# A change to a kernel

A Trainium2 kernel in raw Bass. Each change is traced through the code before it is run; then its result is given, and at the end why.

## The inputs

The reference program's inputs, by name, type and shape:

~~~text
L0_attn_x: float32 [4, 1024, 128]
L0_attn_Wqkv_w: float32 [384, 128]
L0_attn_Wqkv_b: float32 [384]
L0_attn_gn_w: float32 [128]
L0_attn_gn_b: float32 [128]
L0_attn_out_w: float32 [128, 128]
L0_attn_out_b: float32 [128]
L0_ffn_router_w: float32 [16, 128]
L0_ffn_bias: float32 [16]
L0_ffn_gate_w: float32 [16, 128, 128]
L0_ffn_up_w: float32 [16, 128, 128]
L0_ffn_down_w: float32 [16, 128, 128]
L0_ffn_sh_gate_w: float32 [128, 256]
L0_ffn_sh_up_w: float32 [128, 256]
L0_ffn_sh_down_w: float32 [256, 128]
~~~

## The kernel

This version passes the check below. Parts that the changes do not touch are left out, as marked.

~~~python
from contextlib import ExitStack
import concourse.bass as bass
from concourse import mybir
F32 = mybir.dt.float32
F32R = mybir.dt.float32r
ALU = mybir.AluOpType
ACT = mybir.ActivationFunctionType
AX = mybir.AxisListType
P = 128
HEAD = 4
EPS = 1e-5
GROUPS, PER_GROUP = 4, 4
TOP_GROUPS, TOP_K = 2, 4
ROUTED_SCALE = 2.5
SHARED = 2
BLOCK = 512
TILES = BLOCK // P
NEAR_ZERO = 2.0 ** -24
TAKEN = -2.0 ** 126
FIRSTS = (3.0e38, 2.5e38, 2.0e38, 1.5e38)
def macaron_kernel(nc, x, Wqkv_w, Wqkv_b, gn_w, gn_b, out_w, out_b, router_w, bias,
                   gate_w, up_w, down_w, sh_gate_w, sh_up_w, sh_down_w, out):
    BATCH, SEQ, D = x.shape
    E = router_w.shape[0]
    UNITS = SHARED + E
    PAIR = 2 * UNITS
    BT = SEQ // P
    NBLK = BATCH * SEQ // BLOCK
    STEPS = 2 * NBLK
    PAIRS = STEPS // 2
    LAST = PAIRS - 1
    ATT0, ATT1 = 2, BATCH + 2
    LAG = 4
    TS = 2
    SLOTS = 4
    ESEM = 4
    CSEM = 2
    SPREAD = 4
    WARM, FILL = 13, 2
    ROUTE_OPS = 22
    CONSTS = 10
    IDENT_AT = 4
    SQUARE = 32
    ATT_OPS = 18
    ATT_ACT = 9
    ATT_PE = 10
# ... lines 47 to 50 left out
    with ctx:
        def sb(name, shape, dt=F32):
            return ctx.enter_context(nc.sbuf_tensor(name, shape, dt))
        def pb(name):
            return ctx.enter_context(nc.psum_tensor(name, [P, 512], F32))
        def sem(name):
            return ctx.enter_context(nc.semaphore(name))
        X = sb("X", [P, BATCH * BT, P])
        W_in = sb("W_in", [P, UNITS, 3, P])
        W_hi = sb("W_hi", [P, UNITS, 3, P], F32R)
        W_lo = sb("W_lo", [P, UNITS, 3, P], F32R)
        XT = sb("XT", [P, BLOCK])
        XT_hi = sb("XT_hi", [P, 2, BLOCK], F32R)
        XT_lo = sb("XT_lo", [P, 2, BLOCK], F32R)
        S = sb("S", [P, 2, BLOCK])
        T = sb("T", [P, TS, BLOCK])
        A = sb("A", [P, SLOTS, BLOCK])
        A_hi = sb("A_hi", [P, SLOTS, BLOCK], F32R)
        A_lo = sb("A_lo", [P, SLOTS, BLOCK], F32R)
        CB = sb("CB", [P, E, BLOCK])
        YT = sb("YT", [P, BLOCK])
        YB = sb("YB", [P, BLOCK])
        YP = sb("YP", [P, TILES, P])
        XB = sb("XB", [P, BLOCK])
        CTB = sb("CTB", [P, E * TILES])
# ... lines 76 to 81 left out
        XN = sb("XN", [P, TILES, P])
# ... lines 83 to 97 left out
        CT = XB[0:E * TILES, 0:P]
        ones = sb("ones", [P, P])
        ident = sb("ident", [P, P])
        warm = sb("warm", [P, 1])
        half = sb("half", [P, BT])
        before = sb("before", [P, TILES, GROUPS, GROUPS])
        blk1 = sb("blk1", [P, P])
        blkm = sb("blkm", [P, P])
        R_in = sb("R_in", [E, P])
        RT = sb("RT", [P, E])
        ebias = sb("ebias", [P, E])
        Wq = sb("Wq", [P, P + 1])
        Wk_in = sb("Wk_in", [P, P])
        Wv_in = sb("Wv_in", [P, P])
        Wo_in = sb("Wo_in", [P, P])
        WkT = sb("WkT", [P, P])
        WvT = sb("WvT", [P, P])
        WoT = sb("WoT", [P, P])
        bk = sb("bk", [P, 1])
        bvb = sb("bvb", [P, P])
        bob = sb("bob", [P, P])
        gw = sb("gw", [P, 1])
        gb = sb("gb", [P, 1])
        ast = sb("ast", [P, BT, 6])
        adiff = sb("adiff", [P, BT])
        asq = sb("asq", [P, BT])
        anmean = sb("anmean", [P, BT])
        avar = sb("avar", [P, BT])
        arstd = sb("arstd", [P, BT])
        ashift = sb("ashift", [P, BT])
        XA = sb("XA", [P, BT, P + 1])
        XAT = sb("XAT", [P, BT, P])
        GS = sb("GS", [P, P + 1])
        s_row = sb("s_row", [P, P])
        nmu = sb("nmu", [P, 1])
        P1 = sb("P1", [P, P])
        rv = sb("rv", [P, P])
        Gn = sb("Gn", [P, P])
        Gc = sb("Gc", [P, P + 1])
        Mf = sb("Mf", [P, P])
        Mm = sb("Mm", [P, P])
        AT = sb("AT", [P, P + 1])
        Am = sb("Am", [P, P])
        quad = sb("quad", [P, P])
        chvar = sb("chvar", [P, 1])
        chmean = sb("chmean", [P, 1])
        dev = sb("dev", [P, 1])
        dev2 = sb("dev2", [P, 1])
        gvar = sb("gvar", [P, 1])
        dmean = sb("dmean", [P, 1])
        grstd = sb("grstd", [P, 1])
        gsc1 = sb("gsc1", [P, 1])
        zb = sb("zb", [P, P])
        ATs = sb("ATs", [P, P])
        Bm = P1
        XAB = W_in[:, 0:3, :, :].rearrange("p u i d -> p (u i d)")[:, 0:BT * P]
        brow = Mf
        gateP = [pb("gateP0"), pb("gateP1")]
        upP = [pb("upP0"), pb("upP1")]
        yP = pb("yP")
        prepP = pb("prepP")
        backP = pb("backP")
        attP = pb("attP")
        combT = nc.dram_tensor("combT", [STEPS, E, BLOCK], F32, kind="Internal").ap()
        x_rows = nc.dram_tensor("x_rows", [STEPS, BLOCK, P], F32, kind="Internal").ap()
        y_rows = nc.dram_tensor("y_rows", [STEPS, BLOCK, P], F32, kind="Internal").ap()
        xa_rows = nc.dram_tensor("xa_rows", [BATCH, SEQ, P], F32, kind="Internal").ap()
# ... lines 165 to 170 left out
        setup_psum, setup_sb = sem("setup_psum"), sem("setup_sb")
        gate_done, up_done, down_done = sem("gate_done"), sem("up_done"), sem("down_done")
        silu_done, mul_done = sem("silu_done"), sem("mul_done")
        gate_weighted = sem("gate_weighted")
        high_done, low_done = sem("high_done"), sem("low_done")
        y_copied, y_turned, x_updated = sem("y_copied"), sem("y_turned"), sem("x_updated")
        y_stored, y_in, rows_stored, rows_in = sem("y_stored"), sem("y_in"), sem("rows_stored"), sem("rows_in")
        stats_seq, rstd_ready, xn_ready = sem("stats_seq"), sem("rstd_ready"), sem("xn_ready")
        xt_done, xt_hi_ready, xt_lo_ready = sem("xt_done"), sem("xt_hi_ready"), sem("xt_lo_ready")
        xt_ready = sem("xt_ready")
        logits_done, silu_route, route_seq = sem("logits_done"), sem("silu_route"), sem("route_seq")
        norm_seq = sem("norm_seq")
        row_added = sem("row_added")
        ct_done, ct_ready, ct_stored = sem("ct_done"), sem("ct_ready"), sem("ct_stored")
        spread_done = sem("spread_done")
        cb_in = [sem(f"cb_in{i}") for i in range(E // CSEM)]
        stored = sem("stored")
        up_half, mul_half, high_half, low_half = sem("up_half"), sem("mul_half"), sem("high_half"), sem("low_half")
        y_half, y_back_half, x_half = sem("y_half"), sem("y_back_half"), sem("x_half")
        att_seq = sem("att_seq")
        att_pow = sem("att_pow")
# ... lines 192 to 200 left out
        HALVES = (slice(0, BLOCK // 2), slice(BLOCK // 2, BLOCK))
        def unit_at(step, w):
            if isinstance(step, int) and step == STEPS - 1:
                return (w + SHARED) % UNITS
            return w
        def gate_left(step, w):
            unit = unit_at(step, w)
            if unit < SHARED or (isinstance(step, int) and step == 0 and w < SHARED + SPREAD):
                return silu_done, UNITS * step + w + 1
            return gate_weighted, E * step + unit - SHARED + 1
        def weights_stored(t):
            return 16 * min(t + 1, 2) + 64 * max(t - 1, 0)
        @block.sync
        def _(sp):
            sp.dma_start(X[:, 0:TILES, :], x_v[0][:, 0:TILES, :]).then_inc(x_first, 16)
            sp.dma_start(R_in[:, :], router_w).then_inc(router_in, 16)
            sp.dma_start(ebias[:, :], bias.unsqueeze(0).broadcast_to([P, E])).then_inc(ebias_in, 16)
            sp.dma_start(X[:, TILES:BT, :], x_v[0][:, TILES:BT, :]).then_inc(x_second, 16)
            for i, w in enumerate((sh_gate_w, sh_up_w)):
                sp.dma_start(W_in[:, 0:SHARED, i, :],
# ... lines 221 to 223 left out
            for g in range(E // ESEM):
                for i, w in enumerate((gate_w, up_w, down_w)):
                    sp.dma_start(W_in[:, SHARED + g * ESEM:SHARED + (g + 1) * ESEM, i, :],
                                 w[g * ESEM:(g + 1) * ESEM].rearrange("e k m -> k e m")
                                 ).then_inc(w_in[1 + g], 16)
            sp.dma_start(X[:, BT:2 * BT, :], x_v[1]).then_inc(x_third, 16)
            small = ((Wq[:, 0:P], Wqkv_w[0:P]),
                        (Wq[:, P:P + 1], Wqkv_b[0:P].unsqueeze(1)),
# ... lines 232 to 239 left out
            def spread_weights(t):
                sp.wait_ge(ct_ready, t + 1)
                if t < 2:
                    sp.dma_start(combT[t].rearrange("e (j p) -> (e j) p", p=P),
                                 CT).then_inc(ct_stored, 16)
                else:
                    squares = combT[t].rearrange("e (j a c) -> a (e j) c", j=TILES, c=SQUARE)
                    for a in range(P // SQUARE):
                        sp.dma_start(squares[a].rearrange("(m r) c -> r m c", r=SQUARE),
                                     CTB[a * SQUARE:(a + 1) * SQUARE, :].rearrange("r (m c) -> r m c", c=SQUARE)
                                     ).then_inc(ct_stored, 16)
            def load_weights(t):
                sp.wait_ge(ct_stored, weights_stored(t))
                for g in range(SPREAD // CSEM if t == 0 else 0, E // CSEM):
                    if t > 0:
                        sp.wait_ge(gate_weighted, E * (t - 1) + (g + 1) * CSEM)
                    src = combT[t:t + 1, g * CSEM:(g + 1) * CSEM, :]
                    sp.dma_start(CB[:, g * CSEM:(g + 1) * CSEM, :],
                                 src.broadcast_to([P, CSEM, BLOCK])).then_inc(cb_in[g], 16)
            def turn_output(t):
                sp.wait_ge(y_turned, t + 1)
                squares = y_rows[t].rearrange("(m c) (b r) -> b c m r", c=SQUARE, r=SQUARE)
                for b in range(P // SQUARE):
                    sp.dma_start(squares[b], YB[b * SQUARE:(b + 1) * SQUARE, :]
                                 .rearrange("c (m r) -> c m r", r=SQUARE)).then_inc(y_stored, 16)
                sp.wait_ge(y_stored, 64 * (t + 1))
                if t > 0:
                    sp.wait_ge(x_updated, t)
                sp.dma_start(YP[:, :, :], y_rows[t].rearrange("(j p) d -> p j d", p=P)).then_inc(y_in, 16)
            def store_rows(t):
                sp.wait_ge(xn_ready, 2 * (t + 1))
                sp.dma_start(x_rows[t].rearrange("(j p) d -> p j d", p=P),
                             XN[:, :, :]).then_inc(rows_stored, 16)
            def load_squares(t):
                sp.wait_ge(rows_stored, 16 * (t - 2))
                sp.wait_ge(xt_ready, t)
                squares = x_rows[t].rearrange("(m c) (b r) -> b c m r", c=SQUARE, r=SQUARE)
                for b in range(P // SQUARE):
                    sp.dma_start(XB[b * SQUARE:(b + 1) * SQUARE, :].rearrange("c (m r) -> c m r", r=SQUARE),
                                 squares[b]).then_inc(rows_in, 16)
            def store_attention_rows(b):
                sp.wait_ge(xa_ready, b + 1)
                sp.dma_start(xa_rows[b].rearrange("(j p) d -> p j d", p=P),
                             XA[:, :, 0:P]).then_inc(xa_stored, 16)
            def load_attention_squares(b):
                sp.wait_ge(xa_stored, 16 * (b + 1))
                if b == 0:
                    sp.wait_ge(w_lo_done, UNITS)
                else:
                    sp.wait_ge(xat_ready, 2 * b)
                squares = xa_rows[b].rearrange("(m c) (b r) -> b c m r", c=SQUARE, r=SQUARE)
                for i in range(P // SQUARE):
                    sp.dma_start(XAB[i * SQUARE:(i + 1) * SQUARE, :].rearrange("c (m r) -> c m r", r=SQUARE),
                                 squares[i]).then_inc(xa_in, 16)
            def store(t):
                sp.wait_ge(x_updated, t + 1)
                blk = t - NBLK
                sp.dma_start(out_v[blk // 2, blk % 2],
                             X[:, blk * TILES:(blk + 1) * TILES, :]).then_inc(stored, 16)
# ... lines 299 to 330 left out
        def _(pool):
            def split_low(unit):
                pool.wait_ge(w_hi_done, unit + 1)
                pool.tensor_tensor(W_lo[:, unit, :, :], W_in[:, unit, :, :],
                                   W_hi[:, unit, :, :].bitcast(F32),
                                   ALU.subtract).then_inc(w_lo_done, 1)
            def split_activations(n, slot):
                pool.wait_ge(high_done, n + 1)
                pool.tensor_tensor(A_lo[:, slot, :], A[:, slot, :], A_hi[:, slot, :].bitcast(F32),
                                   ALU.subtract).then_inc(low_done, 1)
            def step_rstd(t):
                pool.wait_ge(stats_seq, 4 * (t + 1))
                if isinstance(t, int) and t == 0:
                    pool.tensor_tensor(rstd[:, :], vareps[:, :], half[:, 0:TILES],
                                       ALU.pow).then_inc(rstd_ready, 2)
                    return
                pool.tensor_tensor(rstd[:, :], vareps[:, :], half[:, 0:TILES],
                                   ALU.pow).then_inc(rstd_ready, 1)
                pool.wait_ge(rstd_ready, 2 * t + 1)
                pool.tensor_tensor(shift[:, :], nmean[:, :], rstd[:, :], ALU.mult).then_inc(rstd_ready, 1)
            def residual(t, blk):
                pool.wait_ge(y_in, 16 * (t + 1))
                xb = X[:, blk * TILES:(blk + 1) * TILES, :]
                pool.tensor_tensor(xb, xb, YP[:, :, :], ALU.add).then_inc(x_updated, 1)
            def next_low(t, q):
                pool.wait_ge(xt_hi_ready, t + 1)
                pool.tensor_tensor(XT_lo[:, q, :], XT[:, :], XT_hi[:, q, :].bitcast(F32),
                                   ALU.subtract).then_inc(xt_lo_ready, 1)
            pool.memset(ident[:, :], 0.0).then_inc(const_seq, 1)
            pool.memset(half[:, :], -0.5).then_inc(const_seq, 1)
# ... lines 361 to 379 left out
            step_rstd(0)
            SPLIT_AT = {4: 10, 5: 11, 7: 12, 8: 13, 9: 14, 10: 15, 11: 16, 12: 17}
            def pair(p, first, attention, last):
                n = PAIR * p
                for u in range(PAIR):
                    w, s = u % UNITS, u // UNITS
                    early = first and s == 0
                    if early and u in SPLIT_AT:
                        split_low(SPLIT_AT[u])
                    if first and u == 24:
                        pool.memset(XA[:, :, :], 1.0)
                    if w == (14 if early else 3) and not last:
                        step_rstd(2 * p + s + 2)
                    if w == 13 and not early:
                        residual(2 * p + s - 1, 2 * ((p - 1 + s) % BATCH) + (1 - s))
                    if w == 2 and not early and not (last and s == 1):
                        next_low(2 * p + s + 1, (s + 1) % 2)
                    if attention and u == 4:
                        pool.wait_ge(att_seq, ATT_OPS * (p - ATT0) + 6)
                        pool.tensor_tensor(arstd[:, :], avar[:, :], half[:, :],
                                           ALU.pow).then_inc(att_pow, 1)
                        pool.wait_ge(att_pow, 3 * (p - ATT0) + 1)
                        pool.tensor_tensor(ashift[:, :], anmean[:, :], arstd[:, :],
                                           ALU.mult).then_inc(att_pow, 1)
                    if attention and u == 28:
# ... lines 405 to 431 left out
        def _(pe):
            def product(dst, hi_w, lo_w, hi_x, lo_x, start, stop, low_of_step_0=False):
                pe.matmul(dst, hi_w, hi_x, start=start, stop=False)
                pe.matmul(dst, lo_w, hi_x, start=False, stop=False)
                if low_of_step_0:
                    pe.wait_ge(xt_lo_ready, 1)
                return pe.matmul(dst, hi_w, lo_x, start=False, stop=stop)
            def down(n, u, t):
                w = u % UNITS
                unit = unit_at(t, w)
                if w == 0 and not (isinstance(t, int) and t == 0):
                    pe.wait_ge(y_copied, t)
                if u == PAIR - 1 and isinstance(t, int) and t == STEPS - 1:
                    pe.wait_ge(low_half, 2)
                else:
                    pe.wait_ge(low_done, n + u + 1)
                product(yP[:, :], W_hi[:, unit, 2, :], W_lo[:, unit, 2, :], A_hi[:, u % SLOTS, :],
                        A_lo[:, u % SLOTS, :], w == 0, w == UNITS - 1).then_inc(down_done, 1)
            def transpose_next(t):
                pe.wait_ge(xn_ready, 2 * (t + 1))
                if isinstance(t, int) and t == 1:
                    pe.wait_ge(gate_weighted, 2)
                for j in range(TILES):
                    mm = pe.transpose(prepP[:, j * P:(j + 1) * P], XN[:, j, :], ident[:, :])
                mm.then_inc(xt_done, 1)
            def logits(t):
                pe.wait_ge(xt_ready, t + 1)
                if t >= 1:
                    pe.wait_ge(route_seq, ROUTE_OPS * (t - 1) + 2)
                b = (t - 1) // 2 - ATT0
                if t % 2 and 0 < b <= BATCH:
                    pe.wait_ge(attended, 2 * b + 2)
                for j in range(TILES):
                    mm = pe.matmul(backP[:, j * E:(j + 1) * E], XT[:, j * P:(j + 1) * P], RT[:, :],
                                   start=True, stop=True)
                mm.then_inc(logits_done, 1)
            def transpose_weights(t):
                pe.wait_ge(route_seq, ROUTE_OPS * (t + 1))
                if isinstance(t, int) and t == 0:
                    pe.wait_ge(mul_done, 1)
                pe.transpose((upP[0], attP)[t][:, 0:P], comb[:, :], ident[:, :]).then_inc(ct_done, 1)
            def attention_stage(u, b):
                v = ATT_OPS * b
                if u == 9:
                    pe.wait_ge(xa_ready, b + 1)
                    for j in range(BT):
                        mm = pe.matmul(attP[:, 0:P + 1], XA[:, j, 0:P], XA[:, j, :],
                                       start=(j == 0), stop=(j == BT - 1))
                    mm.then_inc(att_pe, 1)
                if u == 14:
                    pe.wait_ge(att_act, ATT_ACT * b + 3)
                    pe.matmul(attP[:, 0:P], GS[:, 0:P], WvT[:, :], start=True, stop=True)
                    pe.matmul(attP[:, P:2 * P], s_row[:, :], WvT[:, :], start=True, stop=True)
                    pe.matmul(attP[:, 2 * P:3 * P], s_row[:, :], ident[:, :],
                              start=True, stop=True).then_inc(att_pe, 1)
                if u == 17:
                    pe.wait_ge(att_seq, v + 10)
                    pe.matmul(attP[:, 0:P], WkT[:, :], P1[:, :], start=True, stop=True).then_inc(att_pe, 1)
                if u == 19:
                    pe.wait_ge(att_seq, v + 12)
                    pe.matmul(attP[:, 0:P + 1], Mm[:, :], Wq[:, :], start=True, stop=True)
                    pe.matmul(attP[:, 2 * P:3 * P], Wq[:, 0:P], Mm[:, :],
                              start=True, stop=True).then_inc(att_pe, 1)
                if u == 21:
                    pe.wait_ge(att_act, ATT_ACT * b + 5)
                    pe.matmul(attP[:, 0:P + 1], Am[:, :], Gc[:, :], start=True, stop=True).then_inc(att_pe, 1)
                if u == 23:
                    pe.wait_ge(att_seq, v + 14)
                    pe.matmul(attP[:, 2 * P:2 * P + 1], blkm[:, :], chmean[:, :],
                              start=True, stop=True).then_inc(att_pe, 1)
                if u == 26:
                    pe.wait_ge(att_seq, v + 16)
                    pe.matmul(attP[:, 3 * P:3 * P + 1], blkm[:, :], dev2[:, :],
                              start=True, stop=True).then_inc(att_pe, 1)
                if u == 30:
                    pe.wait_ge(att_act, ATT_ACT * b + 8)
                    pe.matmul(attP[:, 0:P], ATs[:, :], WoT[:, :], start=True, stop=True)
                    pe.matmul(attP[:, P:2 * P], zb[:, :], WoT[:, :], start=True, stop=True).then_inc(att_pe, 1)
                if u == 33:
                    pe.wait_ge(att_act, ATT_ACT * b + 9)
# ... lines 512 to 519 left out
            def spread(e):
                for j in range(TILES):
                    c = e * TILES + j
                    mm = pe.transpose(first_weights[e][:, j * P:(j + 1) * P],
                                      comb[:, c:c + 1].broadcast_to([P, P]), ident[:, :])
                mm.then_inc(spread_done, 1)
            def keep_busy(count):
                for _ in range(count):
                    pe.matmul(yP[:, 0:P], ones[:, :], ones[:, :], start=True, stop=True)
            def first_units():
                def one(dst, u, i):
                    return product(dst[:, :], W_hi[:, u, i, :], W_lo[:, u, i, :], XT_hi[:, 0, :],
                                   XT_lo[:, 0, :], True, True, u == 0 and i == 0)
                def gate(u):
                    pe.wait_ge(w_lo_done, u + 1)
                    if u == 0:
                        pe.wait_ge(xt_hi_ready, 1)
                    if u >= 2:
                        pe.wait_ge(silu_done, u - 1)
                    one(gateP[u % 2], u, 0).then_inc(gate_done, 1)
                def up(u):
                    one(first_up[u], u, 1).then_inc(up_done, 1)
# ... lines 542 to 635 left out
        def _(act):
            def split_high(unit):
                if unit == 0:
                    act.wait_ge(w_in[0], 48)
                if unit >= SHARED and (unit - SHARED) % ESEM == 0:
                    act.wait_ge(w_in[1 + (unit - SHARED) // ESEM], 48)
                act.copy(W_hi[:, unit, :, :], W_in[:, unit, :, :]).then_inc(w_hi_done, 1)
            def copy_y(t):
                act.wait_ge(down_done, UNITS * (t + 1))
                if isinstance(t, int) and t == STEPS - 1:
                    act.wait_ge(y_turned, t)
                    for h in range(2):
                        cols = HALVES[h]
                        act.copy(YT[:, cols], yP[:, cols]).then_inc(y_half, 1)
                    return
                if t > 0:
                    act.wait_ge(y_turned, t)
                act.activation(YT[:, :], yP[:, :], ACT.Identity, scale=0.5).then_inc(y_copied, 1)
            def normalise(t, blk, part):
                act.wait_ge(rstd_ready, 2 * (t + 1))
                if t == 3:
                    act.wait_ge(xt_done, t)
                elif t > 3:
                    act.wait_ge(rows_stored, 16 * (t - 3))
                for j in range(part * TILES // 2, (part + 1) * TILES // 2):
                    ins = act.activation(XN[:, j, :], X[:, bass.ds(blk * TILES + j, 1), :]
                                         .rearrange("p o d -> p (o d)"), ACT.Identity,
                                         scale=rstd[:, j:j + 1], bias=shift[:, j:j + 1])
                ins.then_inc(xn_ready, 1)
            def next_full(t):
                act.wait_ge(xt_done, t + 1)
                if not (isinstance(t, int) and t == 0):
                    act.wait_ge(xt_lo_ready, t)
                act.copy(XT[:, :], prepP[:, :]).then_inc(xt_ready, 1)
            def next_high(t, q):
                act.wait_ge(xt_ready, t + 1)
                act.copy(XT_hi[:, q, :], XT[:, :]).then_inc(xt_hi_ready, 1)
            def route_silu(t):
                act.wait_ge(route_seq, ROUTE_OPS * t + 2)
                act.activation(sil[:, :, :], lg[:, :, :], ACT.Silu).then_inc(silu_route, 1)
            def copy_weights(t):
                act.wait_ge(ct_done, t + 1)
                if not (isinstance(t, int) and t == 0):
                    act.wait_ge(ct_stored, 16 * t)
                act.copy(CT, (upP[0], attP)[t][0:E * TILES, 0:P]).then_inc(ct_ready, 1)
            def attention_stage(u, b):
# ... lines 682 to 699 left out
                if u == 20:
                    act.wait_ge(att_pe, ATT_PE * b + 4)
                    act.copy(AT[:, :], attP[:, 0:P + 1]).then_inc(att_act, 1)
                    act.copy(Am[:, :], attP[:, 2 * P:3 * P]).then_inc(att_act, 1)
                if u == 29:
                    act.wait_ge(att_pow, 3 * b + 3)
# ... lines 706 to 711 left out
                if u == 31:
                    act.wait_ge(att_pe, ATT_PE * b + 8)
                    act.copy(Bm[:, :], attP[:, 0:P]).then_inc(att_act, 1)
            def round_high(n, v, filled):
                if isinstance(n, int) and n + v + 1 == PAIR * PAIRS:
                    act.wait_ge(down_done, n + v + 1 - SLOTS)
                    for h, cols in enumerate(HALVES):
                        act.wait_ge(mul_half, h + 1)
                        act.copy(A_hi[:, v % SLOTS, cols], A[:, v % SLOTS, cols]).then_inc(high_half, 1)
                    return
                act.wait_ge(mul_done, n + v + 1)
                if filled:
                    act.wait_ge(down_done, n + v + 1 - SLOTS)
                act.copy(A_hi[:, v % SLOTS, :], A[:, v % SLOTS, :]).then_inc(high_done, 1)
            HIGH_AT = {0: (3,), 1: (4, 5), 3: (6, 7, 8, 9), 4: (10,), 5: (11,), 7: (12,), 8: (13,),
                       9: (14,), 10: (15,), 11: (16,), 12: (17,)}
            def pair(p, first, attention, last):
                n, t0 = PAIR * p, 2 * p
                for u in range(PAIR + (LAG + 1 if last else 0)):
# ... lines 731 to 737 left out
                                act.wait_ge(mul_done, n + u - 1)
                            dst = S[:, u % 2, :]
                        elif first and u < SHARED + SPREAD:
                            if u >= SHARED + 2:
                                act.wait_ge(mul_done, u - 1)
                            dst = T[:, u % TS, :]
                        else:
                            dst = gateP[u % 2][:, :]
                        act.activation(dst, gateP[u % 2][:, :], ACT.Silu).then_inc(silu_done, 1)
                    if first:
                        for unit in HIGH_AT.get(u, ()):
                            split_high(unit)
                    if first and u == 20:
                        act.wait_ge(setup_psum, 2)
                        for i, matrix in enumerate((WkT, WvT, WoT)):
                            act.copy(matrix[:, :], attP[:, i * P:(i + 1) * P]).then_inc(setup_sb, 1)
                    if first and u in (3, 4):
                        round_high(n, 2 * u - 6, False)
                        if u == 3:
                            copy_weights(0)
                            round_high(n, 1, False)
                        normalise(1, 1, u - 3)
                        if u == 4:
                            round_high(n, 3, False)
                    elif u <= PAIR and not (first and u < 5):
                        round_high(n, u - 1, not (first and u - 1 < SLOTS))
                    early = first and s == 0
                    if not (last and s >= 1):
                        if first and u in (6, UNITS):
                            next_full(s + 1)
                        if w == (6 if early else 1):
                            next_high(t0 + s + 1, (s + 1) % 2)
                        if w == (9 if early else 3):
                            route_silu(t0 + s + 1)
                        if early and w == 17:
                            copy_weights(1)
                    if w in ((15, 16) if early else (9,)) and not last:
                        for part in (w - 15,) if early else (0, 1):
                            normalise(t0 + s + 2, 2 * ((p + 1) % BATCH) + s, part)
                    if attention:
                        attention_stage(u, p - ATT0)
            act.wait_ge(const_seq, 2)
            act.activation(warm[:, :], half[:, 0:1], ACT.Silu)
            act.wait_ge(setup_psum, 1)
            act.copy(RT[:, :], attP[:, 3 * P:3 * P + E]).then_inc(setup_sb, 1)
            for unit in range(SHARED):
                split_high(unit)
# ... lines 785 to 796 left out
        def _(dve):
            def merge_stats(seq, base, halves, nmean_out, var_out, tmp):
                dve.wait_ge(seq, base + 1)
                dve.tensor_tensor(tmp[:, 0, :], halves[:, :, 1], halves[:, :, 4], ALU.add)
                dve.tensor_tensor(tmp[:, 1, :], halves[:, :, 1], halves[:, :, 4], ALU.subtract)
                dve.tensor_tensor(tmp[:, 2, :], halves[:, :, 2], halves[:, :, 5], ALU.add).then_inc(seq, 1)
                dve.wait_ge(seq, base + 2)
                dve.tensor_scalar(nmean_out, tmp[:, 0, :], -0.5, None, ALU.mult)
                dve.scalar_tensor_tensor(tmp[:, 3, :], tmp[:, 1, :], 0.25, tmp[:, 1, :], ALU.mult, ALU.mult)
                dve.tensor_scalar(tmp[:, 4, :], tmp[:, 2, :], 1.0 / P, EPS, ALU.mult,
                                  ALU.add).then_inc(seq, 1)
                dve.wait_ge(seq, base + 3)
                dve.tensor_tensor(var_out, tmp[:, 3, :], tmp[:, 4, :], ALU.add).then_inc(seq, 1)
            def merge_in_psum(v):
# ... lines 811 to 814 left out
                both = ast[:, :, :].rearrange("p j (h c) -> p j c h", h=2)[:, :, 1:3, :]
                dve.tensor_reduce(sums, both, AX.X, ALU.add).then_inc(att_seq, 1)
                dve.wait_ge(att_seq, v + 2)
                for dst in (adiff[:, :], diffp):
                    ins = dve.scalar_tensor_tensor(dst, means, 2.0, sums[:, :, 0], ALU.mult, ALU.subtract)
                ins.then_inc(att_seq, 1)
                dve.tensor_scalar(anmean[:, :], sums[:, :, 0], -0.5, None, ALU.mult)
                dve.tensor_scalar(within, sums[:, :, 1], 1.0 / P, EPS, ALU.mult,
# ... lines 823 to 828 left out
            def rows(t, blk):
                for j in range(TILES):
                    ins = dve.bn_stats(bst[:, j, :], X[:, bass.ds(blk * TILES + j, 1), :]
                                       .rearrange("p o d -> p (o d)"))
                ins.then_inc(stats_seq, 1)
            def stats_in_psum(t, bank):
                base = 4 * t
# ... lines 836 to 838 left out
                dve.wait_ge(stats_seq, base + 1)
                dve.tensor_reduce(sums, both, AX.X, ALU.add).then_inc(stats_seq, 1)
                dve.wait_ge(stats_seq, base + 2)
                for dst in (parts[:, 0, :], diffp):
# ... lines 843 to 850 left out
            def stats(t):
                merge_stats(stats_seq, 4 * t, bst, nmean[:, :], vareps[:, :], parts)
            def next_stats(t):
                if isinstance(t, int) and t == 3:
                    dve.wait_ge(xt_ready, t)
                stats_in_psum(t, prepP[:, FREE_AT:FREE_AT + 4 * TILES])
            G16 = TILES * GROUPS
            comb_v = comb[:, 0:E * TILES].rearrange("p (e j) -> p j e", j=TILES)
            def scratch(i, width=E):
                at = TILES * (E * (i + 1))
                return prepP[:, at:at + TILES * width].rearrange("p (t e) -> p t e", t=TILES)
            rcl, score, selp, eqp, picked, wsel = (scratch(i) for i in range(6))
            gscp = scratch(6, GROUPS)
            grank = prepP[:, TILES * (7 * E + GROUPS):TILES * (7 * E + 2 * GROUPS)]
            wsump = prepP[:, TILES * (7 * E + 2 * GROUPS):TILES * (7 * E + 2 * GROUPS + 1)]
            FREE_AT = TILES * (7 * E + 2 * GROUPS + 1)
            def route(t, part):
                base = ROUTE_OPS * t
                sel4 = sel[:, :, :].rearrange("p t (g i) -> p (t g) i", i=PER_GROUP)
                selp4 = selp.rearrange("p t (g i) -> p (t g) i", i=PER_GROUP)
                if part == 0:
                    dve.wait_ge(logits_done, t + 1)
                    flat = backP[:, 0:TILES * E]
                    near_f = near[:, :, :].rearrange("p t e -> p (t e)")
                    dve.tensor_scalar(near_f, flat, 1.0, 1.0, ALU.add,
                                      ALU.is_equal).then_inc(route_seq, 1)
                    dve.wait_ge(route_seq, base + 1)
                    dve.scalar_tensor_tensor(lg[:, :, :].rearrange("p t e -> p (t e)"), near_f, NEAR_ZERO,
                                             flat, ALU.mult, ALU.add).then_inc(route_seq, 1)
                    dve.wait_ge(route_seq, base + 2)
                    dve.reciprocal(rcl, lg[:, :, :]).then_inc(route_seq, 1)
                if part == 1:
# ... lines 883 to 889 left out
                if part == 2:
# ... lines 891 to 895 left out
                    dve.wait_ge(route_seq, base + 7)
                    dve.tensor_reduce(pairs3[:, :, 2], hi2[:, :, :], AX.X, ALU.add).then_inc(route_seq, 1)
                    dve.wait_ge(route_seq, base + 9)
                    dve.tensor_reduce(gsc[:, :, :].rearrange("p t g -> p (t g)"), pairs3[:, :, :],
                                      AX.X, ALU.max).then_inc(route_seq, 1)
                    dve.tensor_reduce(gscp.rearrange("p t g -> p (t g)"), pairs3[:, :, :],
                                      AX.X, ALU.max).then_inc(route_seq, 1)
                if part == 3:
                    dve.wait_ge(route_seq, base + 11)
                    other = gsc[:, :, :].unsqueeze(2).broadcast_to([P, TILES, GROUPS, GROUPS])
                    own = gscp.unsqueeze(3).broadcast_to([P, TILES, GROUPS, GROUPS])
                    eq = eqp.rearrange("p t (g h) -> p t g h", h=GROUPS)
                    dve.tensor_tensor(ahead[:, :, :, 0, :], other, own, ALU.is_gt).then_inc(route_seq, 1)
                    dve.tensor_tensor(eq, other, own, ALU.is_equal).then_inc(route_seq, 1)
                    dve.wait_ge(route_seq, base + 13)
                    dve.tensor_tensor(ahead[:, :, :, 1, :], eq, before[:, :, :, :],
                                      ALU.mult).then_inc(route_seq, 1)
                    dve.wait_ge(route_seq, base + 14)
                    dve.tensor_reduce(grank, ahead[:, :, :, :, :].rearrange("p t g a h -> p (t g) (a h)"),
                                      AX.X, ALU.add).then_inc(route_seq, 1)
                if part == 4:
                    dve.wait_ge(route_seq, base + 15)
# ... lines 918 to 951 left out
            def turn_weights(t):
                dve.wait_ge(route_seq, ROUTE_OPS * (t + 1))
                if t > 2:
                    dve.wait_ge(ct_stored, weights_stored(t - 1))
                dve.transpose(CTB[:, :], comb[:, 0:E * TILES]).then_inc(ct_ready, 1)
            def turn_output(t):
                dve.wait_ge(y_copied, t + 1)
                if t > 0:
                    dve.wait_ge(y_stored, 64 * t)
                dve.transpose(YB[:, :], YT[:, :]).then_inc(y_turned, 1)
            def turn_rows(t):
                dve.wait_ge(rows_in, 64 * (t - 2))
                dve.wait_ge(logits_done, t)
                dve.wait_ge(xt_lo_ready, t)
                dve.transpose(XT[:, :], XB[:, :]).then_inc(xt_ready, 1)
# ... lines 967 to 1032 left out
            def weight(t, u, w):
                e = w - SHARED
                silu, weights = gateP[u % 2][:, :], CB[:, e, :]
                if isinstance(t, int) and t == 0 and e < SPREAD:
                    dve.wait_ge(spread_done, e + 1)
                    silu, weights = T[:, u % TS, :], first_weights[e][:, :]
                elif e % CSEM == 0:
                    loads = t if e < SPREAD else t + 1
                    dve.wait_ge(cb_in[e // CSEM], 16 * loads)
                dve.tensor_tensor(T[:, u % TS, :], silu, weights,
                                  ALU.mult).then_inc(gate_weighted, 1)
            def pair(p, first, attention, last):
                n, t0 = PAIR * p, 2 * p
                for u in range(PAIR):
                    w, s = u % UNITS, u // UNITS
                    early = first and s == 0
                    if w in ((13, 14) if early else (7, 8)) and not (last and s == 1):
                        dve.wait_ge(route_seq, ROUTE_OPS * (t0 + s + 1) + (18 if w in (7, 13) else 19))
                    dve.wait_ge(silu_done, n + u + 1)
                    unit = unit_at(t0 + s, w)
                    if unit < SHARED:
                        gated = S[:, u % 2, :]
                    else:
                        weight(t0 + s, u, unit)
                        gated = T[:, u % TS, :]
                        dve.wait_ge(gate_weighted, E * (t0 + s) + unit - SHARED + 1)
                    if last and u == PAIR - 1:
                        dve.wait_ge(low_done, n + u + 1 - SLOTS)
# ... lines 1061 to 1073 left out
                    if w == 10 and not early and not (last and s == 1):
                        turn_weights(t0 + s + 1)
                    if w == 16 and not early and not last:
                        turn_rows(t0 + s + 2)
                    if not (last and s == 1):
                        if early and u == 7:
                            dve.wait_ge(xt_hi_ready, 2)
                            dve.tensor_tensor(XT_lo[:, 1, :], prepP[:, :], XT_hi[:, 1, :].bitcast(F32),
                                              ALU.subtract).then_inc(xt_lo_ready, 1)
                        at = 6 if early else 0
                        if at + 2 <= w < at + 10:
                            route(t0 + s + 1, w - at - 2)
                    if w == (12 if early else 0) and not last:
                        if early:
                            dve.wait_ge(x_third, 16)
                        elif first:
                            dve.wait_ge(x_rest, 16 * (BATCH - 2))
                        dve.wait_ge(mul_done, n + u + 1)
                        rows(t0 + s + 2, 2 * ((p + 1) % BATCH) + s)
# ... lines 1093 to 1108 left out
            for j in range(TILES):
                ins = dve.tensor_scalar(XN[:, j, :], X[:, j, :], nmean[:, j:j + 1], rstd[:, j:j + 1],
                                        ALU.add, ALU.mult)
                if j % 2:
                    ins.then_inc(xn_ready, 1)
            sums = attP[:, 0:2 * TILES].rearrange("p (j c) -> p j c", c=2)
            diffp, within = attP[:, 2 * TILES:3 * TILES], attP[:, 3 * TILES:4 * TILES]
            both = bst[:, :, :].rearrange("p j (h c) -> p j c h", h=2)[:, :, 1:3, :]
            dve.wait_ge(setup_sb, 1)
            dve.wait_ge(stats_seq, 5)
            dve.tensor_reduce(sums, both, AX.X, ALU.add).then_inc(stats_seq, 1)
            dve.wait_ge(stats_seq, 6)
            for dst in (parts[:, 0, :], diffp):
# ... lines 1122 to 1124 left out
            dve.wait_ge(xt_done, 1)
            dve.tensor_copy(XT[:, :], prepP[:, :]).then_inc(xt_ready, 1)
            dve.wait_ge(stats_seq, 7)
            dve.scalar_tensor_tensor(parts[:, 1, :], parts[:, 0, :], 0.25, diffp, ALU.mult,
# ... lines 1129 to 1158 left out
_INS = ["L0_attn_x", "L0_attn_Wqkv_w", "L0_attn_Wqkv_b", "L0_attn_gn_w", "L0_attn_gn_b",
        "L0_attn_out_w", "L0_attn_out_b", "L0_ffn_router_w", "L0_ffn_bias", "L0_ffn_gate_w",
        "L0_ffn_up_w", "L0_ffn_down_w", "L0_ffn_sh_gate_w", "L0_ffn_sh_up_w", "L0_ffn_sh_down_w"]
_OUTS = [((4, 1024, 128), "float32")]
def kernel(**inputs):
# ... lines 1164 to 1169 left out
    for name in _INS:
        a = _np.ascontiguousarray(inputs[name])
        arrays[f"in_{name}_dram"] = a
        args.append(nc.dram_tensor(f"in_{name}_dram", a.shape, _mybir.dt.from_np(a.dtype), kind="ExternalInput").ap())
    for i, (shape, dtype) in enumerate(_OUTS):
        dt = _mybir.dt.from_np(_np.dtype(dtype))
        args.append(nc.dram_tensor(f"out_{i}_dram", shape, dt, kind="ExternalOutput").ap())
# ... lines 1177 to 1181 left out
~~~

## The check

Each version is built for the chip and then run in the instruction-level simulator with its race detector on. The run must end, and the outputs must be finite and agree with the reference within bounds. A version can fail by a data race, a semaphore race, a deadlock, NaN or inf, wrong values, a read of memory that it has not written, or a refusal by the build. The simulator fills memory that was never written with NaN and refuses most reads of bytes that still belong to an earlier tile.

## Change 1, to the kernel above

~~~diff
--- before.py
+++ after.py
@@ -105,6 +105,7 @@
         blkm = sb("blkm", [P, P])
         R_in = sb("R_in", [E, P])
         RT = sb("RT", [P, E])
+        RT4 = sb("RT4", [P, P // SQUARE, E, 2], F32R)
         ebias = sb("ebias", [P, E])
         Wq = sb("Wq", [P, P + 1])
         Wk_in = sb("Wk_in", [P, P])
@@ -126,7 +127,7 @@
         arstd = sb("arstd", [P, BT])
         ashift = sb("ashift", [P, BT])
         XA = sb("XA", [P, BT, P + 1])
-        XAT = sb("XAT", [P, BT, P])
+        lgT = sb("lgT", [P, P])
         GS = sb("GS", [P, P + 1])
         s_row = sb("s_row", [P, P])
         nmu = sb("nmu", [P, 1])
@@ -138,7 +139,6 @@
         Mm = sb("Mm", [P, P])
         AT = sb("AT", [P, P + 1])
         Am = sb("Am", [P, P])
-        quad = sb("quad", [P, P])
         chvar = sb("chvar", [P, 1])
         chmean = sb("chmean", [P, 1])
         dev = sb("dev", [P, 1])
@@ -150,7 +150,9 @@
         zb = sb("zb", [P, P])
         ATs = sb("ATs", [P, P])
         Bm = P1
+        quad = Gn
         XAB = W_in[:, 0:3, :, :].rearrange("p u i d -> p (u i d)")[:, 0:BT * P]
+        XAT = W_in[:, 3:6, :, :].rearrange("p u i d -> p (u i) d")[:, 0:BT, :]
         brow = Mf
         gateP = [pb("gateP0"), pb("gateP1")]
         upP = [pb("upP0"), pb("upP1")]
@@ -179,6 +181,7 @@
         xt_done, xt_hi_ready, xt_lo_ready = sem("xt_done"), sem("xt_hi_ready"), sem("xt_lo_ready")
         xt_ready = sem("xt_ready")
         logits_done, silu_route, route_seq = sem("logits_done"), sem("silu_route"), sem("route_seq")
+        router_split, logits_turned, logits_summed = sem("router_split"), sem("logits_turned"), sem("logits_summed")
         norm_seq = sem("norm_seq")
         row_added = sem("row_added")
         ct_done, ct_ready, ct_stored = sem("ct_done"), sem("ct_ready"), sem("ct_stored")
@@ -386,13 +389,17 @@
                     early = first and s == 0
                     if early and u in SPLIT_AT:
                         split_low(SPLIT_AT[u])
+                    if first and u == 13:
+                        pool.wait_ge(router_split, 1)
+                        pool.tensor_tensor(RT4[:, :, :, 1], RT[:, :].unsqueeze(1).broadcast_to([P, P // SQUARE, E]),
+                                           RT4[:, :, :, 0].bitcast(F32), ALU.subtract).then_inc(router_split, 1)
                     if first and u == 24:
                         pool.memset(XA[:, :, :], 1.0)
                     if w == (14 if early else 3) and not last:
                         step_rstd(2 * p + s + 2)
                     if w == 13 and not early:
                         residual(2 * p + s - 1, 2 * ((p - 1 + s) % BATCH) + (1 - s))
-                    if w == 2 and not early and not (last and s == 1):
+                    if w == 0 and not early and not (last and s == 1):
                         next_low(2 * p + s + 1, (s + 1) % 2)
                     if attention and u == 4:
                         pool.wait_ge(att_seq, ATT_OPS * (p - ATT0) + 6)
@@ -455,16 +462,28 @@
                     mm = pe.transpose(prepP[:, j * P:(j + 1) * P], XN[:, j, :], ident[:, :])
                 mm.then_inc(xt_done, 1)
             def logits(t):
-                pe.wait_ge(xt_ready, t + 1)
-                if t >= 1:
-                    pe.wait_ge(route_seq, ROUTE_OPS * (t - 1) + 2)
+                if t < 2:
+                    pe.wait_ge(xt_ready, t + 1)
+                    if t == 1:
+                        pe.wait_ge(route_seq, 2)
+                    for j in range(TILES):
+                        mm = pe.matmul(backP[:, j * E:(j + 1) * E], XT[:, j * P:(j + 1) * P], RT[:, :],
+                                       start=True, stop=True)
+                    mm.then_inc(logits_done, 1)
+                    return
+                if t == 2:
+                    pe.wait_ge(router_split, 2)
+                    pe.wait_ge(route_seq, ROUTE_OPS + 2)
+                else:
+                    pe.wait_ge(logits_turned, t - 2)
                 b = (t - 1) // 2 - ATT0
                 if t % 2 and 0 < b <= BATCH:
                     pe.wait_ge(attended, 2 * b + 2)
-                for j in range(TILES):
-                    mm = pe.matmul(backP[:, j * E:(j + 1) * E], XT[:, j * P:(j + 1) * P], RT[:, :],
-                                   start=True, stop=True)
-                mm.then_inc(logits_done, 1)
+                router = RT4[:, :, :, :].rearrange("p a e i -> p (a e i)")
+                pe.wait_ge(xt_hi_ready, t + 1)
+                pe.matmul(backP[:, :], router, XT_hi[:, t % 2, :], start=True, stop=False)
+                pe.wait_ge(xt_lo_ready, t + 1)
+                pe.matmul(backP[:, :], router, XT_lo[:, t % 2, :], start=False, stop=True).then_inc(logits_done, 1)
             def transpose_weights(t):
                 pe.wait_ge(route_seq, ROUTE_OPS * (t + 1))
                 if isinstance(t, int) and t == 0:
@@ -744,9 +763,15 @@
                         else:
                             dst = gateP[u % 2][:, :]
                         act.activation(dst, gateP[u % 2][:, :], ACT.Silu).then_inc(silu_done, 1)
+                    if w == 0 and not first and not (last and s >= 1):
+                        next_high(t0 + s + 1, (s + 1) % 2)
                     if first:
                         for unit in HIGH_AT.get(u, ()):
                             split_high(unit)
+                    if first and u == 6:
+                        act.wait_ge(setup_sb, 1)
+                        act.copy(RT4[:, :, :, 0], RT[:, :].unsqueeze(1).broadcast_to([P, P // SQUARE, E])
+                                 ).then_inc(router_split, 1)
                     if first and u == 20:
                         act.wait_ge(setup_psum, 2)
                         for i, matrix in enumerate((WkT, WvT, WoT)):
@@ -765,8 +790,8 @@
                     if not (last and s >= 1):
                         if first and u in (6, UNITS):
                             next_full(s + 1)
-                        if w == (6 if early else 1):
-                            next_high(t0 + s + 1, (s + 1) % 2)
+                        if first and u in (6, UNITS):
+                            next_high(s + 1, (s + 1) % 2)
                         if w == (9 if early else 3):
                             route_silu(t0 + s + 1)
                         if early and w == 17:
@@ -864,13 +889,27 @@
             grank = prepP[:, TILES * (7 * E + GROUPS):TILES * (7 * E + 2 * GROUPS)]
             wsump = prepP[:, TILES * (7 * E + 2 * GROUPS):TILES * (7 * E + 2 * GROUPS + 1)]
             FREE_AT = TILES * (7 * E + 2 * GROUPS + 1)
+            def turn_logits(t):
+                dve.wait_ge(logits_done, t + 1)
+                for a in range(P // SQUARE):
+                    group = slice(a * SQUARE, (a + 1) * SQUARE)
+                    own = backP[group, :].rearrange("p (j a c) -> p a j c", j=TILES, c=SQUARE)[:, a]
+                    ins = dve.transpose(lgT[group, :].rearrange("p (j c) -> p j c", c=SQUARE), own)
+                ins.then_inc(logits_turned, 1)
+                dve.wait_ge(logits_turned, t - 1)
+                dve.tensor_reduce(prepP[:, 0:TILES * E], lgT[:, :].rearrange("p (k i) -> p k i", i=2), AX.X,
+                                  ALU.add).then_inc(logits_summed, 1)
             def route(t, part):
                 base = ROUTE_OPS * t
                 sel4 = sel[:, :, :].rearrange("p t (g i) -> p (t g) i", i=PER_GROUP)
                 selp4 = selp.rearrange("p t (g i) -> p (t g) i", i=PER_GROUP)
                 if part == 0:
-                    dve.wait_ge(logits_done, t + 1)
-                    flat = backP[:, 0:TILES * E]
+                    if t < 2:
+                        dve.wait_ge(logits_done, t + 1)
+                        flat = backP[:, 0:TILES * E]
+                    else:
+                        dve.wait_ge(logits_summed, t - 1)
+                        flat = prepP[:, 0:TILES * E]
                     near_f = near[:, :, :].rearrange("p t e -> p (t e)")
                     dve.tensor_scalar(near_f, flat, 1.0, 1.0, ALU.add,
                                       ALU.is_equal).then_inc(route_seq, 1)
@@ -1080,6 +1119,8 @@
                             dve.wait_ge(xt_hi_ready, 2)
                             dve.tensor_tensor(XT_lo[:, 1, :], prepP[:, :], XT_hi[:, 1, :].bitcast(F32),
                                               ALU.subtract).then_inc(xt_lo_ready, 1)
+                        if w == 1 and not early:
+                            turn_logits(t0 + s + 1)
                         at = 6 if early else 0
                         if at + 2 <= w < at + 10:
                             route(t0 + s + 1, w - at - 2)
~~~

### Trace

1. The diff, in order.
- New SBUF `RT4` [128,4,16,2] F32R, new `lgT` [128,128]; `XAT` and `quad` lose their own storage.
- `quad` aliases `Gn`; `XAT` aliases `W_in` units 3 to 5.
- New semaphores `router_split`, `logits_turned`, `logits_summed`.
- Pool: low half of `RT4` at `u == 13`; `next_low` moves from w 2 to w 0.
- PE: `logits(t)` for t >= 2 becomes two matmuls into all of `backP`, with other waits.
- ACT: `next_high` moves to w 0 after the silu; high half of `RT4` at u 6.
- DVE: `turn_logits` (reads `backP`, writes `lgT` and `prepP[:, 0:64]`) at w 1; `route` part 0 reads `prepP` for t >= 2.

2. Space. Removed: 8*128*4 = 4096 bytes and 512 bytes. Added: 512 and 512. SBUF use falls.

3. `XAT` shape and lifetime. Units 3:6 give 9 rows of 128, cut to BT = 8, so the shape [128,8,128] is kept. `XAB` covers only units 0:3, so the two are disjoint. Can `XAT` be written while the weights are still needed? The first load of attention squares waits `w_lo_done, UNITS`. The low split reads `W_in` after `w_hi_done`, so both readers are finished. The writer of `XAT` is in an unprinted part. If it follows `xa_in`, which is the data it turns, it inherits that wait. No printed line writes `W_in` again apart from `XAB`.

4. `quad = Gn`. The lines that use both are left out. The printed PE stages use `Gc`, `Mm` and `Am`, never `Gn`. `Gc` and `Mm` are complete by stage u 21, before `chvar`. No printed line shows `Gn` live afterwards; this cannot be settled further.

5. `RT4` contents. E = 16, so one repetition is 32 columns and four make 128. ACT writes index 0 after `setup_sb >= 1`, the increment of its own `RT` copy. Pool waits `router_split >= 1`, subtracts the rounded half and raises it to 2. PE waits for 2 at t = 2. The first read is therefore after both halves. Only ACT can meet the wait for 1 and only Pool adds the second. Both operands are [128,4,16], in SBUF, and Pool touches no PSUM.

6. Arithmetic of the new product. Output row a*32 + 2e + i holds weight half i against every token column, 512 fp32, exactly one bank. The first matmul has `start=True`, the second accumulates. Summing over i gives (hi+lo)*(x_hi+x_lo), so no term is missing.

7. Turning. For a = 1, partitions 32:64, columns `(j a c)` at a = 1 are tokens 128j + 32 + c. The 32x32 block transpose puts token c on partition 32 + c and (e,i) at column 32j + 2e + i. The reduction over i gives column 16j + e, the old `(t e)` layout of `flat`. The Trainium skill on VectorE describes the transpose as working in 32x32 blocks, which fits; it does not say how a 3-D pattern is accepted. Input and output are both [32,4,32] and 4-byte. VectorE may read PSUM, with one PSUM input each time.

8. Semaphore counts. `turn_logits(2)` raises `logits_turned` to 1 and waits t - 1 = 1. `logits(3)` waits t - 2 = 1, `logits(4)` waits 2: each means the preceding bank reading has ended. `logits(2)` waits `route_seq` 22 + 2 = 24, so both `backP` readers of `route(1)` are done. `route(2)` waits `logits_summed` 1, `route(3)` waits 2. In the final pair the s = 1 turn is skipped, as is its route.

9. Are the `lgT` bytes safe between steps? The last transpose carries the increment, and DVE waits for it before the reduce. The reduce is observed through `logits_summed` before the next step's transposes, so the overwrite of `lgT` is covered too.

10. `prepP[:, 0:64]`. Scratch 0 begins at 64*(0+1) = 64, and `FREE_AT` is 4*121 = 484, up to 500. Thus 0:64 overlaps neither. PE's transposed rows for step 2 also live there: `logits(2)` needs `xt_hi_ready` 3, after `xt_ready` 3, after ACT read `prepP`. The reduce comes after `logits_done` 3, so that reader is finished. From step 3 the rows come through `turn_rows`, not `prepP`.

11. `XT` reuse. Logits for t >= 2 no longer read it. `turn_rows(3)` waits `xt_lo_ready, 3`, which follows Pool's read and ACT's rounding. For t = 1 the old reader remains; `turn_rows(3)` still waits `logits_done, 3`, later on the same PE queue.

12. Deadlock question: does PE wait for `next_high` while ACT waits for PE? ACT at w 0 needs `gate_done` of w 0. The place of the `logits` call is left out. In the passing pair 0, `next_full(2)` at u 18 sits after silu 18, and old `logits(2)` waited for it; so the call must follow gate 18. Pool at w 0 waits only for ACT, and `low_done` has a lag of 4 units before `down` needs it. DVE at w 1 has passed the silu and multiply for w 1 (the multiply itself is unprinted), so PE is able to reach a call at w 1 or just afterwards. No cycle appears.

13. Overwrite question: `next_high(t, t%2)` at w 0 of step t-1 reuses the half read by step t-2. For t = 4: step 2 read half 0, and ACT writes it after silu w 0 of step 3. That silu waits for the first gate of step 3. The preceding ACT iteration's `round_high` covers the multiply of w 16, hence its up product. Only the up product of w 17 depends on PE order. If each gate is followed by its own up, the gate of step 3 is issued after it, and the Trainium skill on TensorE states that matmuls start and complete in program order. The old place at w 1 gave one unit more margin. The PE `pair` lines are left out, so gate-ahead ordering can be neither shown nor excluded. Pool's `next_low` inherits the same ordering through `xt_hi_ready`.

14. Pair 0 counts: u 6 gives `next_high(1,1)`, u 18 gives `next_high(2,0)`; the other new call is under `not first`. From pair 1, w 0 with s = 0, 1 gives steps 3, 4. No step is doubled or lost, and the last pair stops at s = 0.

15. `backP` with attention. The odd-step wait on `attended` is retained and stands before the first new matmul. For even t the attention that uses this bank starts late in the pair, well after `turn_logits` at u 19; its own waits are left out. Old logits also needed the whole bank free because of bank collisions, so widening to 512 columns asks for no more bank-level exclusion.

16. Weighing. No printed line shows a certain fault. The riskiest new access is the earlier write of `XT_hi`; it is closed by the wait on the first gate of the step together with PE program order, provided the unprinted order is gate then up. A race there is the leading alternative, followed by a refusal of the 3-D transpose pattern. The forecast is a pass.

Verdict before the run: it passes the check (chance of passing: 69 in 100).

### Result

The version passed the check. It also gave the right result on a Trainium2 chip.

## Why change 1 passed

A near version deadlocked:

~~~text
DeadlockException: Deadlock detected!
simulate(): machine quiescent with 24 timeline(s) still parked — deadlock:
  core 0 I-10529: parked on SemWait { wait: SyncWait { sync_type: semaphore, id: 162, ant_name: Some("high_half"), wait_mode: sem_ge_imm, wait_value: Some(1), wait_reg: None }, receive_overhead_ns: 7 }
  core 0 I-10550: parked on SemWait { wait: SyncWait { sync_type: semaphore, id: 96, ant_name: Some("barrier_Pool_Activation_PE_DVE_SP_gather"), wait_mode: sem_ge_imm, wait_value: Some(4), wait_reg: None }, receive_overhead_ns: 8 }
[cut]
~~~

From that version to this one:

~~~diff
--- before.py
+++ after.py
@@ -764,5 +764,5 @@
                             dst = gateP[u % 2][:, :]
                         act.activation(dst, gateP[u % 2][:, :], ACT.Silu).then_inc(silu_done, 1)
-                    if w == 0 and not first and not (last and s == 1):
+                    if w == 0 and not first and not (last and s >= 1):
                         next_high(t0 + s + 1, (s + 1) % 2)
                     if first:
~~~

The easiest place to break is the moved `next_high` on ACT. The old call stood under `if not (last and s >= 1):`; the new one stands outside that block and must repeat the guard. It does: `if w == 0 and not first and not (last and s >= 1):`.

The bound matters because ACT's loop has a tail in the last pair, `range(PAIR + (LAG + 1 if last else 0))`, which the printed loops of Pool and DVE do not have. With 16 steps, UNITS = 18 and PAIR = 36, the last pair has t0 = 14 and u runs to 40. At u = 36, w = 0 and s = 2. The near version's `s == 1` guard lets `next_high(17, 1)` through, which waits for `xt_ready` 18. The printed calls bring `xt_ready` to 16 only, one per step.

ACT then stops before the `round_high` of unit 35, which stands later in the same iteration and is the one that increments `high_half`. The message shows a waiter on `high_half` for 1. ACT's own entry is likely in the cut part. The rule comes from the code: a wait must have a matching increment, and ACT's queue is in order.

In pair 0, the calls at u 6 and 18 do steps 1 and 2. Later pairs do two steps each, and the last does step 15 alone.

The trace in hindsight. Step 14 decided it: it counted the `next_high` calls and said "the last pair stops at s = 0", which is what `s >= 1` secures. It did not name the ACT tail where s becomes 2, nor the wait for `xt_ready` 18 that would never be met, so the real risk was closed without being seen. Step 16 chose another place, the earlier write of `XT_hi`, as the riskiest.

Steps 3, 4, 12, 13 and 15 rested on left-out lines. The pass settles, for the simulator, the gate and up order of step 13, the `quad` alias of step 4 and the 3-D transpose pattern of step 7. The chip run separately gave right results.

To carry over. When a call moves out of a guarded block in a loop whose last pass has extra tail iterations, evaluate the new guard at the tail values (here u = 36, s = 2) and compare the call's wait with the final count of its semaphore.
